# A change to a kernel

A Trainium2 kernel in raw Bass. Each change is traced through the code before it is run; then its result is given, and at the end why.

## The inputs

From the reference program:

~~~python
kernel_name = 'mk_xattn_ffn_d2_seqx_r8_94d4c2'
~~~

The reference program's inputs, by name, type and shape:

~~~text
x: float32 [4, 256, 256]
ctx_2048: float32 [4, 256, 256]
mask_BxSxS2_ff0: float32 [4, 256, 256]
L0_ffn_w_gate_up: float32 [2048, 256]
L0_ffn_w_proj: float32 [256, 1024]
L1_xattn_wq: float32 [256, 256]
L1_xattn_bq: float32 [256]
L1_xattn_wk: float32 [256, 256]
L1_xattn_bk: float32 [256]
L1_xattn_wv: float32 [256, 256]
L1_xattn_bv: float32 [256]
L1_xattn_wo: float32 [256, 256]
L1_xattn_bo: float32 [256]
L1_ffn_ln_w: float32 [256]
L1_ffn_ff_ln_w: float32 [256]
L1_ffn_wq: float32 [256, 2048]
L1_ffn_wk: float32 [256, 512]
L1_ffn_wv: float32 [256, 512]
L1_ffn_wo: float32 [2048, 256]
L1_ffn_wg: float32 [256, 16]
L1_ffn_w1: float32 [16, 256, 256]
L1_ffn_w3: float32 [16, 256, 256]
L1_ffn_w2: float32 [16, 256, 256]
~~~

## The kernel

This version passes the check below. Parts that the changes do not touch are left out, as marked.

~~~python
import concourse.bass as bass
from concourse import mybir
from contextlib import ExitStack
F32 = mybir.dt.float32
F16 = mybir.dt.float16
BF16 = mybir.dt.bfloat16
I32 = mybir.dt.int32
U16 = mybir.dt.uint16
ALU = mybir.AluOpType
ACT = mybir.ActivationFunctionType
AX = mybir.AxisListType
P = 128
B, S, D = 4, 256, 256
TOKENS = B * S
T = TOKENS // P
KB = D // P
TB = S // P
CHUNK = 512
CHUNKS = TOKENS // CHUNK
TC = CHUNK // P
LN_EPS = 1e-5
# ... lines 22 to 24 left out
INT_ROUND = 1.5 * 2.0 ** 23
ACT_EPS, W_EPS = 1e-4, 1e-6
Q8_EPS = 1e-8
# ... lines 28 to 34 left out
SLOT = 32
XG = XH * SLOT // P
XU = XG * TB
NH, NG, HD = 32, 8, 64
GH = NH // NG
AU = NG * TB
QF = NH * HD
OB = QF // P
NE = 16
TOP_K = 4
WS = 64.0
# ... lines 46 to 49 left out
EW = 3 * KB * D
HROW = 2 * D + 2 * NE
YROWS = TOKENS * TOP_K + 1 + TILES * P
GROUP_AT = (TOKENS * 2 + 1, TOKENS * 3 + 1, TOKENS, 0)
# ... lines 54 to 56 left out
IN_PLACE = (4, 5, 6)
CUT_ORDER = [e for e in range(NE) if e not in IN_PLACE] + list(IN_PLACE)
STORED = NE - len(IN_PLACE)
CUT_WITH = (3, 3, 3, 4)
# ... lines 61 to 77 stand in the diff
QRING = 4
# ... lines 79 to 95 stand in the diff
TURN_RING = 4
def build(nc, a, out):
    top = ExitStack()
    with top:
# ... lines 100 to 104 left out
        xn = sb("xn", [P, T, D], F32)
        work = sb("work", [P, T, D], F32)
        work2 = sb("work2", [P, T, D], F32)
        xt_hi = sb("xt_hi", [P, KB, TOKENS], F16)
        xt_lo = sb("xt_lo", [P, KB, TOKENS], F16)
        ct_hi = sb("ct_hi", [P, B, KB, S], F16)
        ct_lo = sb("ct_lo", [P, B, KB, S], F16)
        ident = sb("ident", [P, P], F32)
# ... lines 113 to 117 left out
        half_neg = sb("half_neg", [P, T], F32)
        stats = sb("stats", [P, T, 6], F32)
        meanvar = sb("meanvar", [P, T, 2], F32)
        shifted = sb("shifted", [P, T], F32)
        rstd = sb("rstd", [P, T], F32)
        rstd2 = sb("rstd2", [P, T], F32)
        amax = sb("amax", [P, 16], F32)
        recip = sb("recip", [P, 16], F32)
        dq = sb("dq", [P, 16], F32)
# ... lines 127 to 133 left out
        bo = sb("bo", [P, D], F32)
        neg_dup = sb("neg_dup", [P, 1], F32)
        ln_w = sb("ln_w", [P, KB], F32)
# ... lines 137 to 178 left out
        xwo_hi = xw([KB, D], F16)
        xwo_lo = xw([KB, D], F16)
# ... lines 181 to 231 left out
        ap_ = [c4([GH, S], F32) for _ in range(3)]
# ... lines 233 to 236 left out
        apt = c5([2, TB, GH * P], F32)
        ka, kb2 = ([c5([NG, 2, HD], F16), t[:, 0:2, :, :].rearrange("p b k n -> p (b k n)")
# ... lines 239 to 245 stand in the diff
        tile_ids = route[:, 64:88].bitcast(F16)[:, 0:TILES]
        first_base = route[:, 97:113]
# ... lines 248 to 250 left out
        earlier = route[:, 273:337].bitcast(BF16)
# ... lines 252 to 261 left out
        order = c6([T * NE], F32)
# ... lines 263 to 293 left out
        ps = top.enter_context(nc.psum_tensor("ps", [P, 8, 512], F32))[:, :, :]
# ... lines 295 to 306 left out
        stat_made = sem("stat_made")
        stats_ready = sem("stats_ready")
        rstd_ready = sem("rstd_ready")
# ... lines 310 to 328 left out
        src_ready = sem("src_ready")
        blocks_transposed = sem("blocks_transposed")
        xt_hi_ready = sem("xt_hi_ready")
        xt_ready = sem("xt_ready")
# ... lines 333 to 364 left out
        x_masked = sem("x_masked")
# ... lines 366 to 373 left out
        x_normed = sem("x_normed")
        xo_out = sem("xo_out")
        xo_added = sem("xo_added")
        proj = sem("proj")
        rope_parts = sem("rope_parts")
# ... lines 379 to 382 left out
        v_ready = sem("v_ready")
# ... lines 384 to 403 left out
        e_cut_ready = sem("e_cut_ready")
        e_kept = [sem(f"e_kept{i}") for i in range(2)]
# ... lines 406 to 433 left out
        y_store = nc.dram_tensor("y_store", (YROWS, D), F32, kind="Internal").ap()
# ... lines 435 to 445 left out
        def ropes_to(n):
            return sum(m <= n for m in ROPES)
        def vals_to(n):
            return sum(m <= n for m in VALS)
# ... lines 450 to 454 left out
        def turn_target(r):
            n, half = TURNS[r][:2]
            b, c, t, _ = SIDE[n]
            rows = slice(t * P, (t + 1) * P)
# ... lines 459 to 498 left out
            return (wo_hi if hi else wo_lo)[:, o:o + OB // 2, :].rearrange("p o d -> p (o d)")
# ... lines 500 to 506 stand in the diff
                src = a[name].rearrange("e (k p) h -> e p k h", p=P)[CUT_ORDER[n]]
                sp.dma_start(dst[:, :, j, :], src).then_inc(stage_loaded[raw_buffer(n)], 16)
        HOMES = ((0, 4), (4, 7), (7, 10), (10, 13), (13, NE))
        def home_group(e):
            return [first <= e < end for first, end in HOMES].index(True)
# ... lines 512 to 515 left out
        def hidden_weights(slot, half, k):
            at = half * EW + k * 3 * D
            return w_exp[:, slot, at:at + 2 * D]
        def down_weights(slot, half, k):
            at = half * EW + k * 3 * D + 2 * D
            return w_exp[:, slot, at:at + D]
        @block.sync
        def _(sp):
# ... lines 524 to 540 left out
            sp.dma_start(bo[:, :], a["bo"].partition_broadcast(P)).then_inc(const_loaded, 16)
# ... lines 542 to 554 left out
            sp.wait_ge(src_ready, 2)
            for n in range(2):
                load_expert(sp, a, n)
# ... lines 558 to 565 stand in the diff
                sp.wait_ge(e_kept[i], 16 * len(range(i, STORED, 2)))
            def turn_by_dma(r):
                n, half, _, _, _ = TURNS[r]
                b, c, t, _ = SIDE[n]
                sp.wait_ge(tok_split, ropes_to(n))
                if r >= FIRST_TURNS + TURN_RING:
                    sp.wait_ge(*moved(r - TURN_RING))
                if c == KEY:
                    if b >= 2:
                        sp.wait_ge(a_scores, (b - 1) * AU)
                    src = (kb2 if half else ka)[t]
                else:
                    if b:
                        sp.wait_ge(a_scores, (b - 1) * AU + (2 * c - 1) * TB + t + 1)
# ... lines 580 to 582 left out
            more = STORED + 1
            for r in range(FIRST_TURNS, len(TURNS)):
                if more < NE and TURNS[r][2] > 12 * (more - STORED) + 2:
                    sp.wait_ge(e_cut_ready, more)
# ... lines 587 to 589 left out
            sp.wait_ge(proj, 12 * B)
# ... lines 591 to 599 left out
            for b in range(B):
                for i, dst in enumerate(y_back):
                    rows = y_store[GROUP_AT[i] + b * S:GROUP_AT[i] + (b + 1) * S, :]
# ... lines 603 to 605 left out
            for b in range(B):
                ts = slice(b * TB, (b + 1) * TB)
# ... lines 608 to 612 left out
        def _(pool):
            steps = 0
            def link(ins):
                nonlocal steps
                steps += 1
                ins.then_inc(pool_step, 1)
                pool.wait_ge(pool_step, steps)
# ... lines 620 to 623 left out
            def root_layernorm(n):
                pool.wait_ge(stats_ready, n + 1)
                link(nc.gpsimd.tensor_scalar(shifted[:, :], meanvar[:, :, 1], LN_EPS, 0.0, ALU.add, ALU.add))
                nc.gpsimd.tensor_tensor(rstd[:, :], shifted[:, :], half_neg[:, :], ALU.pow)\
                    .then_inc(rstd_ready, 1)
# ... lines 629 to 636 left out
            for u in range(U0):
# ... lines 638 to 647 left out
                if u == J0 + 1 or u == U0 - 1:
                    n = 0 if u < U0 - 1 else 1
                    pool.wait_ge(ms0_ready, n + 1)
                    nc.gpsimd.tensor_tensor(inv0, ms0, half_neg[:, 0:TC], ALU.pow).then_inc(inv0_ready, 1)
# ... lines 652 to 654 left out
            def cross_k_lo(b):
                for g in range(XG):
                    if g < 2:
                        pool.wait_ge(xk_y, b * 2 + g + 1)
                    else:
                        pool.wait_ge(xk_y2, b * 2 + g - 1)
# ... lines 661 to 666 stand in the diff
                parts = dst.rearrange("p (k c) -> p k c", k=KB)
                src = e_raw[raw_buffer(n)].rearrange("p (k c) -> p k c", k=KB)
                for k in range(KB):
                    nc.gpsimd.tensor_scalar(parts[:, k, 0:2 * D], src[:, k, 0:2 * D], ff_ln_w[:, k:k + 1], WS,
                                            ALU.mult, ALU.mult)
                return nc.gpsimd.tensor_scalar(parts[:, :, 2 * D:], src[:, :, 2 * D:], WS, 1.0, ALU.mult, ALU.mult)
            def cut_hi(n):
# ... lines 674 to 676 left out
                if 2 <= n < STORED:
                    pool.wait_ge(e_kept[n % 2], 16 * (n // 2))
# ... lines 679 to 681 left out
            def cut_lo(n):
                cut = cut_target(n)
                nc.gpsimd.tensor_tensor(cut[:, EW:2 * EW], e_raw[raw_buffer(n)], cut[:, 0:EW], ALU.subtract)\
                    .then_inc(e_cut_ready, 1)
            for b in range(B):
                if b:
                    pool.wait_ge(x_scores, b * XU)
                cross_k_lo(b)
# ... lines 690 to 709 stand in the diff
                b, c, t, _ = SIDE[n]
                m = ROPES.index(n)
                pool.wait_ge(tok_hi, m + 1)
                y = yb[:, m % 2, :].rearrange("p (h d) -> p h d", d=HD)
                lo, hi = (kb2[t], ka[t]) if c == KEY else (half_heads(n), half_heads(n))
                nc.gpsimd.tensor_tensor(lo[:, :, 0 if c == KEY else 1, :], y, hi[:, :, 0, :], ALU.subtract)\
                    .then_inc(tok_split, 1)
            def rope_sum(n):
                m = ROPES.index(n)
                pool.wait_ge(rope_parts, m + 1)
# ... lines 720 to 729 left out
            for i in range(UNITS + 1):
                before = [n for n in sides_at(i - 1) if n in ROPES] if i else []
                for n in before:
                    rope_sum(n)
                if i:
# ... lines 735 to 740 stand in the diff
                        cut_hi(n)
                    elif part == 1:
# ... lines 743 to 750 stand in the diff
                ts = slice(c * TC, (c + 1) * TC)
                pool.wait_ge(h_hi_made, c + 1)
                nc.gpsimd.tensor_tensor(hrow[:, ts, D:2 * D], work[:, ts, :], hrow[:, ts, 0:D], ALU.subtract)\
# ... lines 754 to 773 left out
        def _(act):
# ... lines 775 to 800 left out
            def split_hi(m, scale):
                for c in range(CHUNKS):
                    for k in range(KB):
                        act.wait_ge(blocks_transposed, 4 * m + c * KB + k + 1)
                        nc.scalar.activation(xt_hi[:, k, c * CHUNK:(c + 1) * CHUNK], ps[:, c * KB + k, :],
                                             ACT.Identity, scale=1.0 if scale is None else scale[:, k:k + 1])\
                            .then_inc(xt_hi_ready, 1)
# ... lines 808 to 844 left out
            def exponentials(b, i):
                n = b * XU + i
                act.wait_ge(x_masked, n + 1)
                if i >= 2 or not isinstance(b, int) or b:
                    act.wait_ge(x_pt_trans, n - 1)
                for h in range(4):
                    nc.scalar.activation(xp[:, i % 2, h, :], masked[:, i % 2, h, :], ACT.Exp,
                                         bias=xnm[:, i % 4, h:h + 1], scale=-1.0).then_inc(x_exp, 1)
            def cross_attend(b, more):
                def pt_second(u):
# ... lines 855 to 858 left out
                    nc.scalar.activation(xpt[:, u % 2, 1, :], ps[:, 5, :], ACT.Copy).then_inc(x_pt2, 1)
                def output(u):
                    act.wait_ge(x_o, b * XU + u + 1)
                    nc.scalar.activation(xot[:, u % TB, u // TB, :], ps[:, 6 + u % 2, 0:P], ACT.Copy)\
                        .then_inc(x_o_read, 1)
                for i in range(2, XU + 4):
                    if more and i == XU + 3:
# ... lines 866 to 868 left out
                    if more and i == XU:
                        cross_q(b + 1)
# ... lines 871 to 880 stand in the diff
            exponentials(0, 1)
# ... lines 882 to 889 stand in the diff
                    act.wait_ge(proj, n + 1)
                    nc.scalar.activation(av[b % 2][:, t, :], ps[:, SIDE_BANK[n], :], ACT.Copy, scale=1.0 / WS)\
                        .then_inc(v_ready, 1)
# ... lines 893 to 895 left out
                if c == KEY:
                    if b:
                        act.wait_ge(*source_free(turn_of(SIDE.index([g for g in SIDE if g[:3] == (b - 1, c, t)][0]))))
                        act.wait_ge(*source_free(turn_of(SIDE.index([g for g in SIDE if g[:3] == (b - 1, c, t)][0]), 1)))
# ... lines 900 to 902 left out
                else:
# ... lines 904 to 906 left out
                    nc.scalar.activation(half_heads(n)[:, :, 0, :], y, ACT.Copy).then_inc(tok_hi, 1)
            def turned_tokens(r):
                act.wait_ge(tok_transposed, r + 1)
                nc.scalar.activation(turn_target(r), heads_bank(TURNS[r][3]), ACT.Copy).then_inc(qt_act, 1)
# ... lines 911 to 936 left out
            for i in range(UNITS + 3):
                if i >= 3:
                    output_hi(i - 3)
                if 2 <= i < UNITS + 2 and i % 2:
# ... lines 941 to 952 stand in the diff
            act.wait_ge(logits_shifted, 1)
            nc.scalar.activation(expw, expw, ACT.Exp).then_inc(logits_exp, 1)
            def turned_in(i):
# ... lines 956 to 958 left out
                nc.scalar.activation(xg[:, i % 2, :, :].rearrange("p k q -> p (k q)"), ps_h[:, i % 2, 0:2 * KB * P],
                                     ACT.Copy).then_inc(xg_ready, 1)
            def turned_act(i):
# ... lines 962 to 964 left out
                nc.scalar.activation(act_t[:, i % 2, :, :].rearrange("p k q -> p (k q)"), ps_h[:, 4 + i % 2, 0:2 * KB * P],
                                     ACT.Copy).then_inc(act_t_ready, 1)
            turned_in(0)
            for i in range(TILES):
# ... lines 969 to 978 left out
                nc.scalar.activation(act_hi[:, i % 2, :], ps[:, 2 + i % 2, 0:D], ACT.Copy).then_inc(m_act_hi, 1)
            turned_act(TILES - 1)
        @block.vector
        def _(vec):
            steps = 0
            def link(ins):
                nonlocal steps
# ... lines 986 to 1000 stand in the diff
                for t in range(T):
                    last = nc.vector.tensor_scalar(xn[:, t, :], x[:, t, :], meanvar[:, t, 0:1], rstd[:, t:t + 1],
                                                   ALU.subtract, ALU.mult)
                if signal is None:
# ... lines 1005 to 1012 stand in the diff
            def q8(src, dst, rows, am, rc, d, signal):
                link(nc.vector.tensor_reduce(am[:, 0:rows], src[:, :, :], AX.X, ALU.max, apply_absolute_value=True))
                link(nc.vector.tensor_scalar(d[:, 0:rows], am[:, 0:rows], 1.0 / 127, Q8_EPS, ALU.mult, ALU.max))
                link(nc.vector.reciprocal(rc[:, 0:rows], d[:, 0:rows]))
                for r in range(rows):
                    last = nc.vector.tensor_scalar(dst[:, r, :], src[:, r, :], rc[:, r:r + 1], 127.0, ALU.mult, ALU.min)
                link(last)
                for r in range(rows):
                    last = nc.vector.tensor_scalar(dst[:, r, :], dst[:, r, :], -127.0, INT_ROUND, ALU.max, ALU.add)
                link(last)
                for r in range(rows):
                    last = nc.vector.tensor_scalar(dst[:, r, :], dst[:, r, :], INT_ROUND, d[:, r:r + 1],
                                                   ALU.subtract, ALU.mult)
                last.then_inc(signal, 1)
# ... lines 1027 to 1110 left out
            def split_lo(m, scale):
                for c in range(CHUNKS):
                    for k in range(KB):
                        vec.wait_ge(xt_hi_ready, 4 * m + c * KB + k + 1)
                        cols = slice(c * CHUNK, (c + 1) * CHUNK)
                        nc.vector.scalar_tensor_tensor(
                            xt_lo[:, k, cols], ps[:, c * KB + k, :],
                            1.0 if scale is None else scale[:, k:k + 1], xt_hi[:, k, cols],
                            ALU.mult, ALU.subtract).then_inc(xt_ready, 1)
# ... lines 1120 to 1209 left out
            def mask_and_max(b, i):
# ... lines 1211 to 1217 left out
                for h in range(4):
                    last = nc.vector.tensor_tensor_reduce(
# ... lines 1220 to 1229 stand in the diff
                        cross_q_halves(b + 1)
                    if more and i == XU + 1:
                        mask_and_max(b + 1, 0)
                    u = i - 2
                    n = b * XU + u
                    vec.wait_ge(x_pt_trans, n + 1)
# ... lines 1236 to 1244 stand in the diff
                    nc.vector.reciprocal(xrec[:, t, :].unsqueeze(2), o[:, :, XD:XD + 1]).then_inc(x_rec, 1)
                    vec.wait_ge(x_rec, b * TB + t + 1)
                    nc.vector.tensor_tensor(work[:, b * TB + t, :].rearrange("p (h d) -> p h d", d=XD), o[:, :, 0:XD],
                                            xrec[:, t, :].unsqueeze(2).broadcast_to([P, XH, XD]), ALU.mult)\
                        .then_inc(x_normed, 1)
# ... lines 1250 to 1254 left out
            mask_and_max(0, 1)
            for b in range(B - 1):
# ... lines 1257 to 1280 stand in the diff
                vec.wait_ge(proj, n + 1)
                if m >= 2:
                    vec.wait_ge(tok_split, m - 1)
                hv = "p (h d) -> p h d"
                src = ps[:, SIDE_BANK[n], :].rearrange(hv, d=HD)
                y, r = yb[:, m % 2, :].rearrange(hv, d=HD), yr[:, m % 2, :].rearrange(hv, d=HD)
                half = HD // 2
                nc.vector.tensor_tensor(y, src, cos[:, t, :].unsqueeze(1).broadcast_to([P, 8, HD]), ALU.mult)
                nc.vector.tensor_tensor(r[:, :, 0:half], src[:, :, half:HD],
                                        sin[:, t, 0:half].unsqueeze(1).broadcast_to([P, 8, half]), ALU.mult)
                nc.vector.tensor_tensor(r[:, :, half:HD], src[:, :, 0:half],
                                        sin[:, t, half:HD].unsqueeze(1).broadcast_to([P, 8, half]), ALU.mult)\
                    .then_inc(rope_parts, 1)
            def rope_whole(n):
                rope(n)
                m = ROPES.index(n)
                vec.wait_ge(rope_parts, m + 1)
# ... lines 1298 to 1320 left out
            def add_attention(b):
                vec.wait_ge(wo_out, (b + 1) * AU)
                for t in range(TB):
                    nc.vector.scalar_tensor_tensor(xn[:, b * TB + t, :], ps[:, 6, t * D:(t + 1) * D], 1.0 / WS,
                                                   xn[:, b * TB + t, :], ALU.mult, ALU.add).then_inc(x4_added, 1)
# ... lines 1326 to 1334 left out
            for i in range(UNITS + 3):
# ... lines 1336 to 1340 left out
                    output_lo(i - 3)
                if i < UNITS:
                    score_max(i)
                if i > AU and i % AU == 3:
                    add_attention(i // AU - 1)
# ... lines 1346 to 1357 stand in the diff
            nc.vector.memset(beyond[:, :, 0:1], 1.0)
            link(nc.vector.memset(all_ones, 1.0))
# ... lines 1360 to 1364 left out
            link(nc.vector.tensor_scalar(logits, ps[:, 4, 0:T * NE], 1.0 / WS, None, ALU.mult))
# ... lines 1366 to 1470 left out
            for b in range(B):
                ts = slice(b * TB, (b + 1) * TB)
# ... lines 1473 to 1479 left out
        def _(pe):
# ... lines 1481 to 1499 left out
            for t in range(T):
                if t >= 4:
                    pe.wait_ge(fp8_scaled, t - 3)
                for k in range(KB):
                    last = mm(ps[:, (t % 4) * 2 + k, 0:D], q_t[:, k, t * P:(t + 1) * P],
# ... lines 1505 to 1511 stand in the diff
                            last = nc.tensor.transpose(ps[:, c * KB + k, t * P:(t + 1) * P],
                                                       src[:, c * TC + t, k * P:(k + 1) * P], ident[:, :])
                        last.then_inc(blocks_transposed, 1)
            pe.wait_ge(fp8_scaled, T)
            transpose_tokens(0, xn)
            pe.wait_ge(w0_ready, 2)
            pe.wait_ge(xt_ready, 4)
# ... lines 1519 to 1573 left out
            def products(dst, pairs):
                n = 0
                for (ah, al), (bh, bl) in pairs:
                    for l, r in ((ah, bh), (ah, bl), (al, bh)):
                        last = mm(dst, l, r, start=(n == 0), stop=(n == 3 * len(pairs) - 1))
                        n += 1
                return last
# ... lines 1581 to 1596 left out
            def project_v(b):
                for t in range(TB):
                    rows = slice(t * P, (t + 1) * P)
# ... lines 1600 to 1602 left out
            def scores(b, u):
# ... lines 1604 to 1613 left out
                for h in range(4):
                    rows = slice(h * SLOT, (h + 1) * SLOT)
# ... lines 1616 to 1645 left out
            def cross_attend(b, more):
                for i in range(2, XU + 3):
                    if i < XU:
                        scores(b, i)
                    if more and i == XU:
                        pe.wait_ge(x_masked, (b + 1) * XU)
                        project_q(b + 1)
# ... lines 1653 to 1658 stand in the diff
                        values(b, i - 3)
                if more:
                    pe.wait_ge(x_o_read, (b + 1) * XU - 1)
                    project_v(b + 1)
                pe.wait_ge(x_o_read, (b + 1) * XU)
                for t in range(TB):
# ... lines 1665 to 1670 stand in the diff
            project_v(0)
            scores(0, 1)
# ... lines 1673 to 1698 stand in the diff
                    w = [(wq_hi[:, k, (c - 1) * 512:c * 512], wq_lo[:, k, (c - 1) * 512:c * 512]) for k in range(KB)]
                rows = slice((b * TB + t) * P, (b * TB + t + 1) * P)
                products(ps[:, SIDE_BANK[n], :], [((xt_hi[:, k, rows], xt_lo[:, k, rows]), w[k]) for k in range(KB)])\
                    .then_inc(proj, 1)
            def turn_tokens(r):
                n, half, _, bank, _ = TURNS[r]
                b, c, t, _ = SIDE[n]
                pe.wait_ge(tok_split, ropes_to(n))
                past = [q for q in range(r) if TURNS[q][3] == bank]
                if past:
                    pe.wait_ge(*read_out(past[-1]))
# ... lines 1710 to 1716 left out
            def a_score(u):
                b, g, t = u // AU, u % AU // TB, u % TB
                L = (t + 1) * P
                if u < 2:
                    pe.wait_ge(v_ready, 2)
# ... lines 1722 to 1735 left out
            def a_turn(u):
# ... lines 1737 to 1740 left out
                if t:
                    if u > 1:
                        pe.wait_ge(a_pt2, u // 2)
                    past = [r for r in range(FIRST_TURNS) if TURNS[r][3] == 4]
# ... lines 1745 to 1767 left out
            def out_projection(u):
# ... lines 1769 to 1772 left out
                for o in range(2):
                    hi, lo = ot_hi[:, u % 4, o, :], ot_lo[:, u % 4, o, :]
                    for l, r in ((hi, wo_hi), (hi, wo_lo), (lo, wo_hi)):
                        first = u % AU == 0 and o == 0 and l is hi and r is wo_hi
# ... lines 1777 to 1784 left out
            for i in range(UNITS + 3):
                if 2 <= i < UNITS + 2:
                    a_turn(i - 2)
                if i < UNITS:
# ... lines 1789 to 1801 stand in the diff
                                [((xt_hi[:, k, rows], xt_lo[:, k, rows]), (wg_hi[:, k, :], wg_lo[:, k, :]))
                                 for k in range(KB)])
# ... lines 1804 to 1849 left out
            def turn_act(i):
# ... lines 1851 to 1853 left out
                for half, src in enumerate((act_hi, act_lo)):
                    for k in range(KB):
                        at = (half * KB + k) * P
# ... lines 1857 to 1943 left out
~~~

## The check

Each version is built for the chip and then run in the instruction-level simulator with its race detector on. The run must end, and the outputs must be finite and agree with the reference within bounds. A version can fail by a data race, a semaphore race, a deadlock, NaN or inf, wrong values, a read of memory that it has not written, or a refusal by the build. The simulator fills memory that was never written with NaN and refuses most reads of bytes that still belong to an earlier tile.

## Change 1, to the kernel above

~~~diff
--- before.py
+++ after.py
@@ -61,17 +61,19 @@
 UNITS = B * AU
 KEY, VAL = 0, 5
 def in_place_order():
-    first = [(KEY, 0), (KEY, 1), (1, 0), (1, 1), (VAL, 0), (VAL, 1), (2, 0), (2, 1)]
-    order = [(0, c, t, -1) for c, t in first]
-    own = [(3, 0), (3, 1), (4, 0), (4, 1)]
-    following = [(KEY, 0), (KEY, 1), (VAL, 0), (VAL, 1), (1, 0), (1, 1), (2, 0), (2, 1)]
-    at = [0, 1, 2, 4, 5, 6, 8, 9, 10, 12, 13, 14]
+    order = [(0, c, t, -1) for c, t in ((KEY, 0), (KEY, 1), (1, 0), (1, 1), (VAL, 0), (VAL, 1))]
+    own = {0: (2, 0), 1: (2, 1), 3: (3, 0), 4: (3, 1), 6: (4, 0), 7: (4, 1)}
+    following = {10: (KEY, 0), 11: (1, 0), 12: (KEY, 1), 13: (1, 1), 14: (VAL, 0), 15: (VAL, 1)}
     for b in range(B):
-        groups = [(b, c, t) for c, t in own] + [(b + 1, c, t) for c, t in following if b + 1 < B]
-        order += [g + (b * AU + u,) for g, u in zip(groups, at)]
+        for u in range(AU):
+            if u in own:
+                order.append((b,) + own[u] + (b * AU + u,))
+            elif u in following and b + 1 < B:
+                order.append((b + 1,) + following[u] + (b * AU + u,))
     return order
 SIDE = in_place_order()
-SIDE_BANK = [(7, 6, 5, 2, 1, 0, 7, 6)[n] if n < 8 else 7 for n in range(len(SIDE))]
+SIDE_BANK = [(7, 6, 5, 2, 1, 0)[n] if n < 6 else 7 for n in range(len(SIDE))]
+TURN_O, OUT_O, TURN_H = 2, 5, 8
 ROPES = [n for n, g in enumerate(SIDE) if g[1] != VAL]
 VALS = [n for n, g in enumerate(SIDE) if g[1] == VAL]
 QS = [n for n, g in enumerate(SIDE) if g[1] not in (KEY, VAL)]
@@ -79,17 +81,10 @@
 def turns_in_order():
     order = [(0, 0, -1, 4, "act"), (0, 1, -1, 3, "vec"), (1, 0, -1, 4, "act"), (1, 1, -1, 3, "vec"),
              (2, 0, -1, 4, "act"), (3, 0, -1, 3, "vec")]
-    at = {(3, 0): 2, (3, 1): 3, (4, 0): 5, (4, 1): 7, (1, 0): 13, (1, 1): 14, (2, 0): 15, (2, 1): 17}
-    keys = {(0, 0): 8, (0, 1): 9, (1, 0): 10, (1, 1): 11}
     later = []
-    for n, (b, c, t, _) in enumerate(SIDE):
-        if n < 4 or c == VAL:
-            continue
-        if c == KEY:
-            later += [(n, h, (b - 1) * AU + keys[t, h]) for h in range(2)]
-        else:
-            later.append((n, 0, t if n < 8 else (b - 1 if c < 3 else b) * AU + at[c, t]))
-    later.sort(key=lambda r: r[2])
+    for n, (b, c, t, u) in enumerate(SIDE):
+        if n >= 4 and c != VAL:
+            later += [(n, h, u + 2) for h in range(2 if c == KEY else 1)]
     return order + [(n, h, u, None, "dma") for n, h, u in later]
 TURNS = turns_in_order()
 FIRST_TURNS = sum(r[2] < 0 for r in TURNS)
@@ -239,7 +234,7 @@
                     .rearrange("p (g m d) -> p g m d", m=2, d=HD)] for t in (ct_hi, ct_lo))
         anm, asum, arec = (tiny[:, i * 16:(i + 1) * 16].rearrange("p (u h) -> p u h", u=4) for i in range(3))
         av = [carver(37888, 38912)([TB, NG * HD], F32), c5([TB, NG * HD], F32)]
-        e_raw = [t[:, 0:EW // D, :].rearrange("p t d -> p (t d)") for t in (xn, work2)]
+        e_raw = [t[:, 0:EW // D, :].rearrange("p t d -> p (t d)") for t in (work2, xn)]
         e_cut = [carver(11264 + i * EW, 11264 + i * EW + EW)([2 * EW], F16) for i in range(2)]
         w_exp = carver(SLOT0, ARENA)([NE, 2 * EW], F16)
         slot_ids = route[:, 0:64].bitcast(F16)
@@ -500,7 +495,13 @@
         def stage_wait(eng, i):
             eng.wait_ge(stage_loaded[i % 2], 16 * sum(FW_DMAS[i % 2:i + 1:2]))
         def raw_buffer(n):
-            return n % 2 if n < STORED else 1
+            return n % 2 if n < STORED else 0
+        def batch_tiles(b):
+            return slice(b * TB, (b + 1) * TB)
+        def batch_tokens(b):
+            return slice(b * S, (b + 1) * S)
+        def mid_bank(b, first):
+            return 7 if b else first
         def load_expert(sp, a, n):
             dst = e_raw[raw_buffer(n)].rearrange("p (k w h) -> p k w h", k=KB, w=3)
             for j, name in enumerate(("w1", "w3", "w2")):
@@ -558,8 +559,9 @@
             for n in range(STORED):
                 sp.wait_ge(e_cut_ready, n + 1)
                 sp.dma_start(e_store[CUT_ORDER[n]], e_cut[n % 2]).then_inc(e_kept[n % 2], 16)
-                if n + 2 <= STORED:
+                if n + 2 < STORED:
                     load_expert(sp, a, n + 2)
+            load_expert(sp, a, STORED)
             def expert_home(e):
                 sp.dma_start(w_exp[:, expert_slot(e), :], e_store[e]).then_inc(fetched[home_group(e)], 16)
             for i in range(2):
@@ -661,6 +663,15 @@
                     nc.gpsimd.tensor_tensor(kl[:, g, :], ky[:, g, :], kh[:, g, :], ALU.subtract).then_inc(xk_ready, 1)
             pool.wait_ge(xw_loaded, 80)
             nc.gpsimd.tensor_scalar(mask, mask, -1.0, 1.0, ALU.mult, ALU.mult).then_inc(mask_negated, 1)
+            def root_mid(b):
+                ts = batch_tiles(b)
+                pool.wait_ge(stats_ready, 3 + b + 1)
+                link(nc.gpsimd.tensor_scalar(shifted[:, ts], meanvar[:, ts, 1], LN_EPS, 0.0, ALU.add, ALU.add))
+                link(nc.gpsimd.tensor_tensor(rstd[:, ts], shifted[:, ts], half_neg[:, ts], ALU.pow))
+                link(nc.gpsimd.tensor_tensor(shifted[:, ts], rstd[:, ts], rstd[:, ts], ALU.mult))
+                link(nc.gpsimd.tensor_tensor(shifted[:, ts], shifted[:, ts], meanvar[:, ts, 1], ALU.mult))
+                link(nc.gpsimd.tensor_scalar(shifted[:, ts], shifted[:, ts], LN_EPS, 0.0, ALU.add, ALU.add))
+                nc.gpsimd.tensor_tensor(rstd2[:, ts], shifted[:, ts], half_neg[:, ts], ALU.pow).then_inc(rstd_ready, 1)
             def cut_target(n):
                 return e_cut[n % 2] if n < STORED else w_exp[:, expert_slot(CUT_ORDER[n]), :]
             def scaled_weights(n, dst):
@@ -690,20 +701,16 @@
                 for n in range(sum(CUT_WITH[:b]), sum(CUT_WITH[:b + 1])):
                     cut_hi(n)
                     cut_scaled(n)
+                    if n == STORED - 1:
+                        root_mid(0)
                     cut_lo(n)
-            root_layernorm(3)
-            def root_rms(n):
-                pool.wait_ge(stats_ready, n)
+            def root_rms():
+                pool.wait_ge(stats_ready, 3 + B + 1)
                 link(nc.gpsimd.tensor_tensor(shifted[:, :], meanvar[:, :, 0], meanvar[:, :, 0], ALU.mult))
                 link(nc.gpsimd.tensor_tensor(shifted[:, :], shifted[:, :], meanvar[:, :, 1], ALU.add))
                 link(nc.gpsimd.tensor_scalar(shifted[:, :], shifted[:, :], LN_EPS, 0.0, ALU.add, ALU.add))
                 nc.gpsimd.tensor_tensor(rstd2[:, :], shifted[:, :], half_neg[:, :], ALU.pow)\
                     .then_inc(rstd_ready, 1)
-            pool.wait_ge(rstd_ready, 4)
-            link(nc.gpsimd.tensor_tensor(shifted[:, :], rstd[:, :], rstd[:, :], ALU.mult))
-            link(nc.gpsimd.tensor_tensor(shifted[:, :], shifted[:, :], meanvar[:, :, 1], ALU.mult))
-            link(nc.gpsimd.tensor_scalar(shifted[:, :], shifted[:, :], LN_EPS, 0.0, ALU.add, ALU.add))
-            nc.gpsimd.tensor_tensor(rstd2[:, :], shifted[:, :], half_neg[:, :], ALU.pow).then_inc(rstd_ready, 1)
             for t in range(TB):
                 nc.gpsimd.memset(kb2[t][:, :, 1, :], 0.0).then_inc(kb_zeroed, 1)
             def token_lo(n):
@@ -735,6 +742,8 @@
                     normalise(i - 1)
                 for n in before:
                     token_lo(n)
+                if i % AU == OUT_O + 1 and i // AU + 1 < B:
+                    root_mid(i // AU + 1)
                 if i % 4 == 0 and 0 < i // 4 <= 3 * len(IN_PLACE):
                     n, part = STORED + (i // 4 - 1) // 3, (i // 4 - 1) % 3
                     if part == 0:
@@ -743,8 +752,8 @@
                         cut_scaled(n)
                     else:
                         cut_lo(n)
-            root_rms(5)
-            pool.wait_ge(src_ready, 5)
+            root_rms()
+            pool.wait_ge(src_ready, 2 + 2 * B + 1)
             nc.gpsimd.iota(trash_ids, pattern=[[P, TILES]], base=2 * TOKENS + 1, channel_multiplier=1)\
                 .then_inc(trash_made, 1)
             for c in range(2):
@@ -871,10 +880,23 @@
                         cross_k(b + 1)
                     if i < XU + 2:
                         pt_second(i - 2)
+                    if not more and i == XU:
+                        turned_o_hi(0)
                     if i < XU:
                         exponentials(b, i)
                 if more:
                     exponentials(b + 1, 1)
+            def turned_o_hi(b):
+                act.wait_ge(blocks_transposed, 8 + 2 * b + 1)
+                nc.scalar.activation(xt_hi[:, :, batch_tokens(b)],
+                                     ps[:, mid_bank(b, 0), :].rearrange("p (k q) -> p k q", k=KB), ACT.Copy)\
+                    .then_inc(xt_hi_ready, 1)
+            def turned_h_hi(b):
+                act.wait_ge(blocks_transposed, 8 + 2 * b + 2)
+                for k in range(KB):
+                    last = nc.scalar.activation(xt_hi[:, k, batch_tokens(b)], ps[:, mid_bank(b, 3), k * S:(k + 1) * S],
+                                                ACT.Identity, scale=ln_w[:, k:k + 1])
+                last.then_inc(xt_hi_ready, 1)
             cross_q(0)
             cross_k(0)
             exponentials(0, 0)
@@ -882,8 +904,7 @@
             with act.Fori(0, B - 1) as b:
                 cross_attend(b, True)
             cross_attend(B - 1, False)
-            split_hi(2, None)
-            split_hi(3, ln_w)
+            turned_h_hi(0)
             def token_hi(n):
                 b, c, t, _ = SIDE[n]
                 if c == VAL:
@@ -941,12 +962,19 @@
                     pt_second(i - 2)
                 for n in sides_at(i - 1) if i else []:
                     token_hi(n)
+                if i % AU == TURN_O + 1 and i // AU + 1 < B:
+                    turned_o_hi(i // AU + 1)
+                if i % AU == TURN_H + 1 and i // AU + 1 < B:
+                    turned_h_hi(i // AU + 1)
+                if i == 0:
+                    for k in range(2):
+                        act.wait_ge(e_kept[k], 16 * len(range(k, STORED, 2)))
                 if i < UNITS:
                     exponentials(i)
             def row_hi(c):
                 ts = slice(c * TC, (c + 1) * TC)
                 nc.scalar.activation(hrow[:, ts, 0:D], work[:, ts, :], ACT.Copy).then_inc(h_hi_made, 1)
-            act.wait_ge(src_ready, 5)
+            act.wait_ge(src_ready, 2 + 2 * B + 1)
             row_hi(0)
             split_hi(4, ff_ln_w)
             row_hi(1)
@@ -986,15 +1014,18 @@
                 steps += 1
                 ins.then_inc(vec_step, 1)
                 vec.wait_ge(vec_step, steps)
+            stats_begun = 0
             def stat(t, src):
+                nonlocal stats_begun
+                stats_begun += 1
                 nc.vector.bn_stats(stats[:, t, :], src[:, t, :]).then_inc(stat_made, 1)
-            def aggregate(n):
-                vec.wait_ge(stat_made, (n + 1) * T)
-                for t in range(T):
+            def aggregate(tiles=range(T)):
+                vec.wait_ge(stat_made, stats_begun)
+                for t in tiles:
                     last = nc.vector.bn_aggr(meanvar[:, t, :], stats[:, t, :])
                 last.then_inc(stats_ready, 1)
             def layernorm(n, signal=None, meanwhile=None):
-                aggregate(n)
+                aggregate()
                 if meanwhile:
                     meanwhile()
                 vec.wait_ge(rstd_ready, n + 1)
@@ -1005,8 +1036,8 @@
                     link(last)
                 else:
                     last.then_inc(signal, 1)
-            def rms_scale(n):
-                vec.wait_ge(rstd_ready, n + 1)
+            def rms_scale():
+                vec.wait_ge(rstd_ready, 3 + B + 1)
                 for t in range(T):
                     last = nc.vector.tensor_scalar(work[:, t, :], xn[:, t, :], rstd2[:, t:t + 1], None, ALU.mult)
                 last.then_inc(src_ready, 1)
@@ -1220,10 +1251,67 @@
                         masked[:, i % 2, h, :], ps[:, h, 0:S], mask[:, b, i % 2, :],
                         1.0, 3.4e38, ALU.add, ALU.min, xnm[:, i % 4, h:h + 1])
                 last.then_inc(x_masked, 1)
+            def o_scale(b):
+                ts = batch_tiles(b)
+                link(nc.vector.tensor_reduce(amax[:, ts], work[:, ts, :], AX.X, ALU.max, apply_absolute_value=True))
+                link(nc.vector.tensor_scalar(dq[:, ts], amax[:, ts], 1.0 / 127, Q8_EPS, ALU.mult, ALU.max))
+                link(nc.vector.reciprocal(recip[:, ts], dq[:, ts]))
+            def o_quantise(b):
+                tiles = range(b * TB, (b + 1) * TB)
+                for t in tiles:
+                    last = nc.vector.tensor_scalar(work[:, t, :], work[:, t, :], recip[:, t:t + 1], 127.0, ALU.mult, ALU.min)
+                link(last)
+                for t in tiles:
+                    last = nc.vector.tensor_scalar(work[:, t, :], work[:, t, :], -127.0, INT_ROUND, ALU.max, ALU.add)
+                link(last)
+                for t in tiles:
+                    last = nc.vector.tensor_scalar(work[:, t, :], work[:, t, :], INT_ROUND, dq[:, t:t + 1],
+                                                   ALU.subtract, ALU.mult)
+                last.then_inc(src_ready, 1)
+                ts = batch_tiles(b)
+                link(nc.vector.tensor_tensor(x[:, ts, :], x[:, ts, :], bo[:, :].unsqueeze(1).broadcast_to([P, TB, D]),
+                                             ALU.add))
+            def turned_o_lo(b):
+                vec.wait_ge(xt_hi_ready, 8 + 2 * b + 1)
+                nc.vector.tensor_tensor(xt_lo[:, :, batch_tokens(b)],
+                                        ps[:, mid_bank(b, 0), :].rearrange("p (k q) -> p k q", k=KB),
+                                        xt_hi[:, :, batch_tokens(b)], ALU.subtract).then_inc(xt_ready, 1)
+            def add_cross(b):
+                for t in range(TB):
+                    row = b * TB + t
+                    vec.wait_ge(xo_out, row + 1)
+                    nc.vector.scalar_tensor_tensor(x[:, row, :], ps[:, mid_bank(b, 1), t * D:(t + 1) * D], 1.0 / WS,
+                                                   x[:, row, :], ALU.mult, ALU.add).then_inc(xo_added, 1)
+                for t in range(TB):
+                    row = b * TB + t
+                    vec.wait_ge(xo_added, row + 1)
+                    stat(row, x)
+                aggregate(range(b * TB, (b + 1) * TB))
+            def normal_rows(b):
+                vec.wait_ge(rstd_ready, 3 + b + 1)
+                tiles = range(b * TB, (b + 1) * TB)
+                for t in tiles:
+                    last = nc.vector.tensor_scalar(xn[:, t, :], x[:, t, :], meanvar[:, t, 0:1], rstd[:, t:t + 1],
+                                                   ALU.subtract, ALU.mult)
+                link(last)
+                for t in tiles:
+                    last = nc.vector.tensor_scalar(work[:, t, :], xn[:, t, :], rstd2[:, t:t + 1], None, ALU.mult)
+                last.then_inc(src_ready, 1)
+            def turned_h_lo(b):
+                vec.wait_ge(xt_hi_ready, 8 + 2 * b + 2)
+                for k in range(KB):
+                    last = nc.vector.scalar_tensor_tensor(xt_lo[:, k, batch_tokens(b)],
+                                                          ps[:, mid_bank(b, 3), k * S:(k + 1) * S], ln_w[:, k:k + 1],
+                                                          xt_hi[:, k, batch_tokens(b)], ALU.mult, ALU.subtract)
+                last.then_inc(xt_ready, 1)
             def cross_attend(b, more):
                 for i in range(2, XU + 2):
                     if i < XU:
                         mask_and_max(b, i)
+                    if more and b == B - 2 and i == XU:
+                        vec.wait_ge(x_normed, TB + 1)
+                        o_scale(0)
+                        o_quantise(0)
                     if more and i == XU:
                         cross_q(b + 1)
                         cross_k(b + 1)
@@ -1236,9 +1324,13 @@
                     if u >= 2:
                         vec.wait_ge(x_o, n - 1)
                     nc.vector.tensor_copy(xpt[:, u % 2, 0, :], ps[:, 4, :]).then_inc(x_pt, 1)
+                    if not more and i == XU:
+                        turned_o_lo(0)
                 if more:
                     mask_and_max(b + 1, 1)
                     cross_v(b + 1)
+                else:
+                    add_cross(0)
                 for t in range(TB):
                     vec.wait_ge(x_turned_back, b * TB + t + 1)
                     o = ps[:, 4 + t, :].rearrange("p (h d) -> p h d", d=SLOT)
@@ -1257,24 +1349,9 @@
                 cross_attend(b, True)
             cross_attend(B - 1, False)
             vec.wait_ge(x_normed, T + 1)
-            q8(work, work, T, amax, recip, dq, src_ready)
-            link(nc.vector.tensor_tensor(x[:, :, :], x[:, :, :], bo[:, :].unsqueeze(1).broadcast_to([P, T, D]), ALU.add))
-            split_lo(2, None)
-            for t in range(T):
-                vec.wait_ge(xo_out, t + 1)
-                nc.vector.scalar_tensor_tensor(x[:, t, :], ps[:, 4 + t % 4, 0:D], 1.0 / WS, x[:, t, :],
-                                               ALU.mult, ALU.add).then_inc(xo_added, 1)
-                if t:
-                    vec.wait_ge(xo_added, t)
-                    stat(t - 1, x)
-            vec.wait_ge(xo_added, T)
-            stat(T - 1, x)
-            vec.wait_ge(e_cut_ready, STORED)
-            for i in range(2):
-                vec.wait_ge(e_kept[i], 16 * len(range(i, STORED, 2)))
-            layernorm(3)
-            rms_scale(4)
-            split_lo(3, ln_w)
+            vec.wait_ge(e_cut_ready, STORED - 1)
+            normal_rows(0)
+            turned_h_lo(0)
             def rope(n):
                 b, c, t, _ = SIDE[n]
                 m = ROPES.index(n)
@@ -1346,12 +1423,26 @@
                 for n in sides_at(i):
                     if n in ROPES:
                         rope(n)
+                if i // AU + 1 < B:
+                    nb, at = i // AU + 1, i % AU
+                    if at == 0:
+                        o_scale(nb)
+                    elif at == 1:
+                        o_quantise(nb)
+                    elif at == TURN_O + 1:
+                        turned_o_lo(nb)
+                    elif at == OUT_O:
+                        add_cross(nb)
+                    elif at == OUT_O + 2:
+                        normal_rows(nb)
+                    elif at == TURN_H + 1:
+                        turned_h_lo(nb)
                 if i == UNITS:
                     nc.vector.tensor_tensor(x[:, 0:T - TB, :], x[:, 0:T - TB, :], xn[:, 0:T - TB, :], ALU.add)
             add_attention(B - 1)
             vec.wait_ge(x4_added, T)
-            aggregate(4)
-            rms_scale(5)
+            aggregate()
+            rms_scale()
             nc.vector.tensor_tensor(x[:, T - TB:T, :], x[:, T - TB:T, :], xn[:, T - TB:T, :], ALU.add)
             split_lo(4, ff_ln_w)
             nc.vector.memset(sel[:, T * NE:], 0.0)
@@ -1505,7 +1596,7 @@
                               cq[:, t // TB, k, :], start=True, stop=True)
                 last.then_inc(fp8_product, 1)
             def transpose_tokens(m, src):
-                pe.wait_ge(src_ready, m + 1)
+                pe.wait_ge(src_ready, m + 1 if m < 2 else 2 + 2 * B + 1)
                 for c in range(CHUNKS):
                     for k in range(KB):
                         for t in range(TC):
@@ -1653,6 +1744,11 @@
                         project_k(b + 1)
                     if more and i > XU:
                         scores(b + 1, i - XU - 1)
+                    if not more and i == XU:
+                        pe.wait_ge(x_masked, B * XU)
+                        turn_mid(0, 0, 0)
+                    if not more and i == XU + 2:
+                        project_o(0)
                     if i < XU + 2:
                         turn(b, i - 2)
                     if i >= 3:
@@ -1665,6 +1761,21 @@
                     for g in range(XG):
                         last = nc.tensor.transpose(ps[:, 4 + t, g * P:(g + 1) * P], xot[:, t, g, :], ident[:, :])
                     last.then_inc(x_turned_back, 1)
+            def turn_mid(b, step, bank):
+                pe.wait_ge(src_ready, 2 + 2 * b + step + 1)
+                for k in range(KB):
+                    for t in range(TB):
+                        at = k * S + t * P
+                        last = nc.tensor.transpose(ps[:, bank, at:at + P], work[:, b * TB + t, k * P:(k + 1) * P],
+                                                   ident[:, :])
+                last.then_inc(blocks_transposed, 1)
+            def project_o(b):
+                pe.wait_ge(xt_ready, 8 + 2 * b + 1)
+                for t in range(TB):
+                    rows = slice((b * TB + t) * P, (b * TB + t + 1) * P)
+                    products(ps[:, mid_bank(b, 1), t * D:(t + 1) * D],
+                             [((xt_hi[:, k, rows], xt_lo[:, k, rows]), (xwo_hi[:, k, :], xwo_lo[:, k, :]))
+                              for k in range(KB)]).then_inc(xo_out, 1)
             project_q(0)
             project_k(0)
             scores(0, 0)
@@ -1673,26 +1784,30 @@
             with pe.Fori(0, B - 1) as b:
                 cross_attend(b, True)
             cross_attend(B - 1, False)
-            transpose_tokens(2, work)
-            pe.wait_ge(xt_ready, 12)
-            for t in range(T):
-                rows = slice(t * P, (t + 1) * P)
-                if t >= 4:
-                    pe.wait_ge(xo_added, t - 3)
-                products(ps[:, 4 + t % 4, 0:D],
-                         [((xt_hi[:, k, rows], xt_lo[:, k, rows]), (xwo_hi[:, k, :], xwo_lo[:, k, :]))
-                          for k in range(KB)]).then_inc(xo_out, 1)
-            pe.wait_ge(xo_added, T)
-            transpose_tokens(3, work)
-            pe.wait_ge(xt_ready, 16)
+            turn_mid(0, 1, mid_bank(0, 3))
+            pe.wait_ge(xt_ready, 8 + 2)
             pe.wait_ge(fw_ready, FW)
+            def side_bank_free(u):
+                past = max((m for m in range(len(SIDE)) if SIDE_BANK[m] == 7 and SIDE[m][3] < u),
+                           key=lambda m: SIDE[m][3])
+                nb = u // AU + 1
+                mids = [(u // AU * AU + at, w) for at, w in ((TURN_O, (xt_ready, 8 + 2 * nb + 1)),
+                                                            (OUT_O, (xo_added, (nb + 1) * TB)),
+                                                            (TURN_H, (xt_ready, 8 + 2 * nb + 2)))
+                        if nb < B and SIDE[past][3] < u // AU * AU + at < u]
+                if mids:
+                    pe.wait_ge(*mids[-1][1])
+                elif SIDE[past][1] == VAL:
+                    pe.wait_ge(v_ready, vals_to(past))
+                else:
+                    pe.wait_ge(rope_parts, ropes_to(past))
             def project(n):
                 b, c, t, _ = SIDE[n]
-                past = [m for m in range(n) if SIDE_BANK[m] == SIDE_BANK[n]]
-                if past and SIDE[past[-1]][1] == VAL:
-                    pe.wait_ge(v_ready, vals_to(past[-1]))
-                elif past:
-                    pe.wait_ge(rope_parts, ropes_to(past[-1]))
+                u = SIDE[n][3]
+                if u >= 0:
+                    side_bank_free(u)
+                    if u % AU > TURN_H and b:
+                        pe.wait_ge(xt_ready, 8 + 2 * b + 2)
                 if c in (KEY, VAL):
                     w = [(wkv_hi[:, c // 5, k, :], wkv_lo[:, c // 5, k, :]) for k in range(KB)]
                 else:
@@ -1789,13 +1904,23 @@
                     a_score(i)
                 for n in sides_at(i):
                     project(n)
+                if i // AU + 1 < B:
+                    nb, at = i // AU + 1, i % AU
+                    if at in (TURN_O, OUT_O, TURN_H):
+                        side_bank_free(i)
+                    if at == TURN_O:
+                        turn_mid(nb, 0, 7)
+                    elif at == OUT_O:
+                        project_o(nb)
+                    elif at == TURN_H:
+                        turn_mid(nb, 1, 7)
                 if 2 <= i < UNITS + 2:
                     a_values(i - 2)
                 if i >= 3:
                     out_projection(i - 3)
             pe.wait_ge(x4_added, T)
             transpose_tokens(4, work)
-            pe.wait_ge(xt_ready, 20)
+            pe.wait_ge(xt_ready, 8 + 2 * B + 4)
             for t in range(T):
                 rows = slice(t * P, (t + 1) * P)
                 last = products(ps[:, 4, t * NE:(t + 1) * NE],
~~~

### Trace

1. Hunks in order.
- Schedule: `SIDE` is rebuilt with six sides up front and the rest at chosen units. `SIDE_BANK` is 7 from n = 6. `TURN_O, OUT_O, TURN_H = 2, 5, 8`. DMA turns go to u + 2.
- `e_raw` becomes (work2, xn). `raw_buffer` is 0 from STORED. Helpers for batch tiles, tokens and bank are added.
- sync: the load of expert 13 moves after the store loop.
- Pool: `root_mid(b)` per batch, `root_rms` with stats_ready 3+B+1, and src_ready 2+2B+1.
- ACT: `turned_o_hi`, `turned_h_hi` into xt_hi, and e_kept waits at i == 0.
- Vector: `aggregate(tiles)` and `rms_scale` change; `o_scale`, `o_quantise`, `turned_o_lo`, `add_cross`, `normal_rows`, `turned_h_lo` are placed in or right after cross attention for batch 0 and in the unit loop for batches 1 to 3.
- PE: `turn_mid`, `project_o`, `side_bank_free`. Banks are 0, 1, 3 for batch 0 and 7 for the others.

2. Constants. TB = 2, T = 8, NG = 8, AU = 16, UNITS = 64, EW//D = 6, STORED = 13. The earlier `wait_ge(xt_ready, 12)` after pass m = 2 fixes four increments per split pass, so xt_ready, xt_hi_ready and blocks_transposed stand at 8 after passes 0 and 1.

3. Do the expert buffers still hold? Experts 0, 2, ..., 12 use work2, and 1, ..., 11 use xn. Expert 13 goes to work2 after `e_cut_ready` reaches 13, so expert 12 has been read. Vector writes xn only after `wait_ge(e_cut_ready, STORED - 1)` = 12, which covers expert 11, the last in xn. The stage_loaded wait inside `cut_hi` is left out and cannot be checked.

4. Does `root_mid(0)`, placed before `cut_lo(12)`, block anyone? It needs stats_ready 4 from `add_cross(0)`, which needs xo_out and pool's earlier `cross_k_lo(3)`. The e_cut_ready wait of Vector comes after `add_cross(0)` and asks only for 12. No cycle here.

5. Counts. stats_ready is 3, then one per batch (7), then 8, matching `3 + B + 1`. rstd_ready has the same values. src_ready is 2, plus two per batch = 10, plus 1 = 11, matching `2 + 2 * B + 1`. blocks_transposed and xt_hi_ready reach 8 + 8 = 16, and pass 4 asks for 4*4 + 1 = 17 first. xt_ready ends at 16 + 4 = 20. All agree.

6. Batch 0 in the last cross attention. With four scores units per batch, PE waits x_masked B * XU, so the readers of banks 0 to 3 are done before `turn_mid(0, 0, 0)`. src_ready 3 comes from `o_quantise(0)` in the Vector pass b = B - 2, which is a Python loop there, so the comparison is on an int. ACT reads bank 0 after blocks_transposed 9, and Vector after xt_hi_ready 9. Those are ordered.

7. Bank 1 in batch 0: `project_o` increments xo_out after each t, and both t write one bank (columns 0:256, then 256:512). `add_cross` reads columns 0:256 after `wait_ge(xo_out, row + 1)`. At row 0 the PE may be writing t = 1 in the same bank while Vector reads it. The Trainium skill's page on PSUM says an engine pair on one bank and quadrant collides even at disjoint columns, and asks for guards by bank. Nothing orders this pair. The bytes are disjoint; whether the conflict is met depends on overlap in time, and the old code used four banks. This is a possible fault, kept for weighing.

8. Unit loop, batch 1 prepared during batch 0 (nb = 1). Sides by unit: n = 0..5 have u = -1, n = 6 is at u = 0 with (2,0), n = 7 at u = 1 with (2,1), n = 8 at u = 3 with (3,0), n = 9 at u = 4, then 6 and 7. All of these from n = 6 on are in ROPES, since c is not VAL.
- i = 0: `side_bank_free(0)` has past = n 0 (the bank 7 side with u = -1) and waits its rope. Vector runs `o_scale(1)`.
- i = 1: past = n 6, rope wait. Vector ropes n 7 and then runs `o_quantise(1)`, src_ready 5.
- i = 2: PE calls `side_bank_free(2)`, past = n 7, then `turn_mid(1, 0, 7)` waits src_ready 2 + 2 + 0 + 1 = 5, which has been given. blocks_transposed becomes 11.

9. i = 3 on the PE: `project(8)` calls `side_bank_free(3)`. past is n 7 with u = 1. In mids the TURN_O entry satisfies `1 < 2 < 3`, so the PE waits (xt_ready, 8 + 2*1 + 1) = 11. So far xt_ready has 8, plus `turned_o_lo(0)`, plus `turned_h_lo(0)` = 10. The eleventh increment is `turned_o_lo(1)` on Vector.

10. Where is that on Vector? It sits under `elif at == TURN_O + 1`, that is i = 3, and stands below `for n in sides_at(i): if n in ROPES: rope(n)` in the same pass. Both engines call the same `sides_at(i)`; its body is left out, but SIDE's fourth field gives unit 3 to n = 8, and `side_bank_free` uses that field. `rope(8)` begins with `vec.wait_ge(proj, n + 1)` = 9. proj stands at 8 until `project(8)` ends. The PE therefore waits for xt_ready 11 before giving proj 9, and Vector waits for proj 9 before giving xt_ready 11. Could ACT or another engine raise either? Only Vector increments xt_ready in the printed code, and only `project` increments proj. The cycle is closed on every schedule.

11. Do the other slots show the same shape? For OUT_O = 5, `add_cross` is at Vector i = 5, before the rope of the side at 6: sound. For TURN_H = 8, `turned_h_lo` is at i = 9, and the next side is at 10: sound. Only TURN_O = 2 with a side at unit 3 meets its own consumer in one pass.

12. Other new operands. `turned_o_hi` reads one PSUM bank and writes SBUF fp16; `turned_o_lo` has a single PSUM input; `root_mid` stays in SBUF on GpSimd. `stats_begun` counts every `stat` issued, and the final `aggregate()` waits them all. Nothing is illegal.

13. Weighing. The wait cycle at unit 3 (PE on xt_ready 11, Vector on proj 9) holds on every schedule and stops the run. The shared bank 1 between `project_o` and `add_cross` comes earlier but depends on overlap and touches disjoint columns, so it ranks second. The forecast is a hang.

Verdict before the run: it deadlocks (chance of passing: 4 in 100).

### Result

The version failed with a data race.

~~~text
PsumBankConflict: PSUM bank conflict (core 0): DVE READ(ps) and the earlier PE WRITE(ps) both use PSUM bank 1, partitions 0-31, and nothing orders them: the earlier instruction is PE instruction #1448 and engine DVE is only synchronized with PE instructions through #1442.
Prior Instruction I-6921 :  PE Matmult out=[dt.float32@ps_set+768:[[4096, 128], [1, 256]]] in=[dt.float16@arena_set+56576:[[77824, 128], [1, 256]], dt.float16@xt_lo_set+1152:[[2048, 128], [1, 128]]] start_tensor_calc=False stop_tensor_calc=True tile_size=(128, 128) tile_position=(0, 0)  update:S[xo_out]++1
Current Instruction I-3994 : DVE TensorScalarPtr wait:S[xo_out]>=1 out=[dt.float32@x_set:[[2048, 128], [1, 256]]] in=[dt.float32@ps_set+512:[[4096, 128], [1, 256]], 0.015625, dt.float32@x_set:[[2048, 128], [1, 256]]] op0=AluOpType.mult reverse0=False op1=AluOpType.add reverse1=False apply_transpose=False is_tensor_scalar_addr=False is_scalar_tensor_tensor=True is_tensor_tensor_scan=False negate_second_output=False  update:S[xo_added]++1
~~~

## Trying a fix

Step 7 found it: the Vector read waiting `xo_out` >= 1 meets PE instruction #1448 in bank 1, with Vector synchronized only through #1442. `add_cross` must await both rows. The wait cycle of step 10 stands behind it and likely stops the run next; `turned_o_lo` must precede `rope`.

~~~diff
--- before.py
+++ after.py
@@ -1280,5 +1280,5 @@
                 for t in range(TB):
                     row = b * TB + t
-                    vec.wait_ge(xo_out, row + 1)
+                    vec.wait_ge(xo_out, (b + 1) * TB)
                     nc.vector.scalar_tensor_tensor(x[:, row, :], ps[:, mid_bank(b, 1), t * D:(t + 1) * D], 1.0 / WS,
                                                    x[:, row, :], ALU.mult, ALU.add).then_inc(xo_added, 1)
@@ -1421,4 +1421,6 @@
                 if i > AU and i % AU == 3:
                     add_attention(i // AU - 1)
+                if i // AU + 1 < B and i % AU == TURN_O + 1:
+                    turned_o_lo(i // AU + 1)
                 for n in sides_at(i):
                     if n in ROPES:
@@ -1430,6 +1432,4 @@
                     elif at == 1:
                         o_quantise(nb)
-                    elif at == TURN_O + 1:
-                        turned_o_lo(nb)
                     elif at == OUT_O:
                         add_cross(nb)
~~~

Both row products of a batch end before Vector reads their bank, and PE needs no `xo_added` between them, so the stronger wait cannot block. At unit 3, `turned_o_lo(1)` now gives `xt_ready` 11 before `rope(8)` waits for `proj` 9, which opens the cycle. The counts stay. The main risk is the removed Vector waits on `e_kept`: a left-out buffer that shares bytes with `e_cut` may race in the unit loop. Chance of passing: 66 in 100.

The patched version passed the check.

The run confirms both repairs together; neither hunk was run alone, and the patched version was not run on a chip. The race is cured. Row 0's addition can no longer overlap row 1's products, an overlap that one bank forbids. The first "must" is too strong: separate banks would also serve. The second is too: moving the side from unit 3, with the bank 7 waits of `side_bank_free` adjusted to its new place, would also serve. The feared `e_kept` race, a guess at left-out lines, did not appear. The wait now repeats harmlessly for the second row.

## Why change 1 failed

The deciding rule is that PSUM must be guarded by bank and quadrant, not by address. The Trainium skill's PSUM page states it, and reports a TensorE write against a VectorE read there as `PSUM_COLLISION` with mostly wrong read data, disjoint columns included. A chip would probably be harmed: the second tile's matmuls follow at once, so overlap is likely; no chip run is shown.

The removed code had the same kind of per-tile wait, but `ps[:, 4 + t % 4, 0:D]` put neighbouring tiles in different banks, with `pe.wait_ge(xo_added, t - 3)` guarding reuse.

The trace in hindsight. Step 7 found the fault, then discounted it: "whether the conflict is met depends on overlap in time". The check asks whether a semaphore orders the pair, and step 7 itself wrote "Nothing orders this pair", so the report was certain. Step 13 said rightly that it comes earlier, since `add_cross(0)` runs in cross attention, before any unit of the later loop, yet ranked it second for overlap and disjoint columns. Neither reason counts in this check.

The wait cycle of steps 9 and 10 follows from the printed lines, with `sides_at` read as step 10 reads it. The failing run stopped earlier, so the cycle itself was never seen in a run. The patched version does not have it: `turned_o_lo` now stands above the rope loop.

Step 6 says "four scores units per batch". The `g - 1` branch of `cross_k_lo`, and a 32-column SLOT that must hold XD + 1 columns, point to XG = 4 and XU = 8. Its ordering claim uses `B * XU` and is unaffected.

To carry over. When a change packs outputs that had separate PSUM banks into one bank, check that every access to that bank and quadrant by another engine is ordered before or after each write there. Waiting for the last write does this, and so does making the next write wait for the read; a per-tile count on disjoint columns alone does neither. Rank such an unordered pair by where it stands in the program, not by the chance of overlap.
